# A change to a kernel

A Trainium2 kernel in raw Bass. Each change is traced through the code before it is run; then its result is given, and at the end why.

## The inputs

From the reference program:

~~~python
kernel_name = 'mk_perceiver_d1_seqx_r8_75bda9'
~~~

The reference program's inputs, by name, type and shape:

~~~text
x: float32 [16, 64, 128]
ctx_1024: float32 [16, 1601, 128]
L0_xattn_ln1_g: float32 [128]
L0_xattn_ln1_b: float32 [128]
L0_xattn_ln2_g: float32 [128]
L0_xattn_ln2_b: float32 [128]
L0_xattn_Wq: float32 [128, 1024]
L0_xattn_Wkv: float32 [128, 2048]
L0_xattn_Wo: float32 [1024, 128]
L0_attn_Wq: float32 [256, 128]
L0_attn_Wk: float32 [256, 128]
L0_attn_Wv: float32 [256, 128]
L0_attn_Wo: float32 [128, 256]
L0_attn_lq1: float32 [16, 8]
L0_attn_lk1: float32 [16, 8]
L0_attn_lq2: float32 [16, 8]
L0_attn_lk2: float32 [16, 8]
L0_attn_rms_scale: float32 [16]
L0_ffn_gate_w: float32 [8, 128]
L0_ffn_gate_b: float32 [8]
L0_ffn_expert_w: float32 [8, 128, 128]
L0_ffn_expert_b: float32 [8, 128]
~~~

## The kernel

This version passes the check below. Parts that the changes do not touch are left out, as marked.

~~~python
import concourse.bass as bass
from concourse import mybir
from contextlib import ExitStack
F32 = mybir.dt.float32
F16 = mybir.dt.float16
BF16 = mybir.dt.bfloat16
ALU = mybir.AluOpType
ACT = mybir.ActivationFunctionType
AX = mybir.AxisListType
B, NQ, D = 16, 64, 128
NCTX = 1601
H, DH = 16, 64
COLS = H * NQ
# ... lines 14 to 21 stand in the diff
OSCALE = 1024.0
WMAX = 32768.0
QMAX = 64.0
NPB = 4
TB = 8
SH, SD = 16, 8
NE = 8
class Turn:
    def __init__(self, off):
        self.off = off
    def plus(self, d):
        return Turn(self.off + d)
    def times(self, per, add=0):
        return per * self.off + add
class Signal:
    def __init__(self, sem, per=1, start=0):
        self.sem, self.per, self.start = sem, per, start
    def upto(self, turn, k=0):
        return turn.plus(-self.start).times(self.per, k + 1)
# ... lines 41 to 46 left out
M_ORDER += LONG[22:24]
assert sorted(M_ORDER) == sorted(LONG + SHORT)
def some(first, count):
# ... lines 50 to 66 stand in the diff
    order = []
    for u, (early, late) in enumerate(PLAN):
        order += early + ([("ol", 0), ("ol", 1)] if u == LATENTS_AT else []) + late
    return {item: n % 2 for n, item in enumerate(order)}
BANK = bank_of_items()
# ... lines 72 to 83 stand in the diff
    with es:
        def sb(name, shape, dt=F32):
            return es.enter_context(nc.sbuf_tensor(name, shape, dt))
        def sem(name, per=1, start=0):
            return Signal(es.enter_context(nc.semaphore(name)), per, start)
        ident = sb("ident", [128, 128])
        ident16 = sb("ident16", [128, 128], F16)
        ones = sb("ones", [128, 128])
        ones16 = sb("ones16", [1, 64], F16)
# ... lines 93 to 105 left out
        q_hi = [part(2048 * p, 1024, F16) for p in range(2)]
        q_lo = [part(2048 * p + 1024, 1024, F16) for p in range(2)]
        p_hi = [part(4096 + 1024 * k, 512, F16) for k in range(NPB)]
        p_lo = [part(4608 + 1024 * k, 512, F16) for k in range(NPB)]
# ... lines 110 to 117 left out
        G_lo = sb("G_lo", [128, H, 256], F16)
        WO_hi = sb("WO_hi", [128, H, 256], F16)
        WO_lo = sb("WO_lo", [128, H, 256], F16)
        wkv_sb = WO_hi[:].rearrange("p h c -> p (h c)").bitcast(F32)
        wq_sb = WO_lo[:].rearrange("p h c -> p (h c)").bitcast(F32)[:, 0:H * DH]
        amax = sb("amax", [128, 5])
        amax_of = sb("amax_of", [1, 3])
        sigma = sb("sigma", [128, 2])
# ... lines 126 to 143 stand in the diff
        sm = sb("sm", [128, 8, 16])
        stc = sb("stc", [128, TILES, 6])
        smc = sb("smc", [128, 8, TILES])
        mhalf = sb("mhalf", [128, 16])
        mx = sb("mx", [128, 8, 4])
        m16 = sb("m16", [128, 8], F16)
        xres = raw[0][:, 0:TB, :]
# ... lines 151 to 176 left out
        S = es.enter_context(nc.psum_tensor("S", [128, 4, 512], F32))
        OA = es.enter_context(nc.psum_tensor("OA", [128, 2, 512], F32))
        WW = es.enter_context(nc.psum_tensor("WW", [128, 2, 512], F32))
        W = [WW[:, k, :] for k in range(2)]
        ld_wq, ld_wk, ld_wv, ld_wo = (sem("ld_" + n) for n in ("wq", "wk", "wv", "wo"))
        ld_lk = sem("ld_lk")
# ... lines 183 to 226 left out
        s_done = sem("s_done", UNITS)
        e_done = sem("e_done", UNITS)
        lo_done = sem("lo_done", UNITS)
# ... lines 230 to 240 stand in the diff
        den_col = sem("den_col", 16)
        den_scaled = sem("den_scaled")
        den_inv = sem("den_inv")
# ... lines 244 to 250 left out
        split_hi = sem("split_hi", GROUPS)
        split = sem("split", GROUPS)
        curT = sem("curT")
        curk = sem("curk")
        m16_done = sem("m16_done")
# ... lines 256 to 264 stand in the diff
            first, last = ctx_in[b:b + 1, 0:FULL * 128, :], ctx_in[b:b + 1, FULL * 128:NCTX, :]
            sp.dma_start(raw[p][:, 0:FULL, :],
                         first.rearrange("o (p t) d -> p (o t) d", t=FULL)).then_inc(ld_raw[p].sem, 16)
            sp.dma_start(raw[p][0:REST, FULL, :],
                         last.rearrange("o p d -> p (o d)")).then_inc(ld_raw[p].sem, 16)
# ... lines 270 to 279 left out
        def wo_slice(t, g):
            first, _ = wo_heads(g)
# ... lines 282 to 309 left out
        def stats_combine(P, n, link, half=0.5, st=st, sm=sm, scale=1.0, eps=EPS):
# ... lines 311 to 326 left out
        def raw_loaded(turn):
            return 32 * (turn.off // 2) + 32
        def landed(turn):
            return turn.times(16, 16)
        def transposes(sp, turn):
            p = turn.off % 2
            def columns(t, lo, hi):
                return t[p][:, 128 * lo:128 * hi].rearrange("q (t k) -> q t k", k=128)
            if turn.off >= 2:
                sp.wait_ge(s_done.sem, s_done.upto(turn.plus(-2), LAT))
            sp.wait_ge(split_hi.sem, split_hi.upto(turn, 1))
            sp.dma_start(columns(xT_hi, 0, 8), xk_hi[p][:, 0:8], transpose=True).then_inc(xt_first.sem, 16)
            sp.wait_ge(split_hi.sem, split_hi.upto(turn, GROUPS - 1))
# ... lines 340 to 345 stand in the diff
            sp.wait_ge(den_inv.sem, den_inv.upto(turn))
            row = inv_dram[turn.off % 2]
            sp.dma_start(row.rearrange("(p j) -> p j", j=8), rinv[:]).then_inc(inv_row.sem, 16)
            sp.wait_ge(inv_row.sem, landed(turn))
            sp.dma_start(rb[:], row.rearrange("(o n) -> o n", o=1).to_broadcast([128, COLS])).then_inc(rb_in.sem, 16)
        def denominators(eng, vec, turn):
            eng.wait_ge(oa_free.sem, oa_free.upto(turn))
            eng.wait_ge(free["ol"].sem, free["ol"].upto(turn, 1))
            vec.tensor_tensor(srow[:], o_sb[0:1, 0, :], o_sb[0:1, 1, :], ALU.add).then_inc(srow_done.sem, 1)
        def normalise_outputs(eng, vec, turn):
            for k in range(2):
                cols = slice(k * HALF, (k + 1) * HALF)
# ... lines 358 to 361 left out
        def outputs_low(eng, vec, turn):
            for k in range(2):
                cols = slice(k * HALF, (k + 1) * HALF)
# ... lines 365 to 392 left out
        ex_mm, ex_bias, ex_xb, ex_scaled, ex_summed, ex_even, ex_odd, ex_out = (
            sem("ex_" + n) for n in ("mm", "bias", "xb", "scaled", "summed", "even", "odd", "out"))
        tail_pool = sem("tail_pool")
        wt_t, wt_c = sem("wt_t"), sem("wt_c")
        lam_in, lam_exp = sem("lam_in"), sem("lam_exp")
        vb_clear = sem("vb_clear")
# ... lines 399 to 405 stand in the diff
            return {TB: (), SIDES: (TB - 2, TB - 1)}.get(n, (n - 2,) if n >= 2 else ())
        def side(n):
            return Turn(n - 1)
        def early_bank(k):
            return W[k][:, 0:128 * (4 if k == 0 else EARLY - 4)]
# ... lines 411 to 416 left out
        def early_sums(dve, k):
            if k == 0:
                wait(dve, "x1t", Turn(0))
                dve.wait_ge(ld_res.sem, 16)
                dve.wait_ge(split.sem, split.upto(LAST, GROUPS - 1))
            tiles = xres[:, 4 * k:min(4 * k + 4, EARLY), :].rearrange("p t d -> p (t d)")
            return nc.vector.tensor_tensor(tiles, early_bank(k), tiles, ALU.add)
        def early_variances(dve, link, u):
            if u == X1_AT:
# ... lines 426 to 432 stand in the diff
                    ins = nc.vector.bn_stats(st[:, t, :], xres[:, t, :])
                link(ins)
                stats_combine(128, EARLY, link).then_inc(var_rdy.sem, 1)
        def early_columns(pe):
            wait(pe, "h", Turn(0))
            for k in range(2):
                for t in range(4 * k, min(4 * k + 4, EARLY)):
                    ins = nc.tensor.transpose(W[k][:, 128 * (t % 4):128 * (t % 4) + 128], hn[:, t, :], ident[:])
            ins.then_inc(ta["ht"].sem, 1)
        def early_columns_out(act):
            wait(act, "ht", Turn(0))
            act.wait_ge(pv_done.sem, pv_done.upto(LAST.plus(-1), TILES - 1))
# ... lines 445 to 461 left out
        def ln_statistics(link, k):
# ... lines 463 to 465 left out
            nc.vector.tensor_scalar(ln[:, k, 2:3], ln[:, k, 1:2], EPS, None, ALU.add).then_inc(ta["var"].sem, 1)
# ... lines 467 to 487 left out
        def lambdas_scalar(act):
            act.wait_ge(lam_in.sem, 1)
            nc.scalar.activation(lexp[:], lsum[:], ACT.Exp).then_inc(lam_exp.sem, 1)
# ... lines 491 to 507 left out
        def small_weights_tensor(pe, g):
# ... lines 509 to 521 left out
            if g == 2:
                pe.wait_ge(free["q"].sem, free["q"].upto(Turn(0), 3))
# ... lines 524 to 543 left out
        def first(turn):
# ... lines 545 to 565 left out
        def tail_vector(dve, link):
            def maxima(t, k):
                dve.wait_ge(ta["scores"].sem, ta["scores"].upto(t, k))
                src = S[:, 2 * k:2 * k + 2, :].rearrange("p g (k m) -> p (g k) m", m=64)
                nc.vector.tensor_reduce(amx[:, 16 * k:16 * k + 16], src, AX.X, ALU.max).then_inc(ta["max"].sem, 1)
# ... lines 571 to 576 left out
            def combine(t):
# ... lines 578 to 591 left out
                nc.vector.tensor_tensor(Ob[:].rearrange("p (h d) -> p h d", h=SH), v[:, :, 0, :], v[:, :, 1, :],
                                        ALU.add).then_inc(ta["ob"].sem, 1)
# ... lines 594 to 625 left out
            def gating(g):
                lo, n = GATES[g][0], len(GATES[g])
# ... lines 628 to 636 left out
                def first_choice():
                    largest(L(0), L(1), L(2), 0, 1)
                    nc.vector.tensor_tensor(L(8), L(0), bc(G1(0), NE), ALU.subtract).then_inc(ta["gexp_in"].sem, 1)
# ... lines 640 to 752 left out
        def tail_scalar(act, outputs, latent_outputs, outputs_high, projected):
            def exp(t, k):
                act.wait_ge(ta["shifted"].sem, ta["shifted"].upto(t, k))
                e = E[t.off % 2][:, 2 * k:2 * k + 2].rearrange("p g c k n -> p (g c k n)")
                nc.scalar.activation(e, e, ACT.Exp, scale=SD ** -0.5).then_inc(ta["exp"].sem, 1)
# ... lines 758 to 773 left out
            def gate_exponentials(g):
                wait(act, "gexp_in", Turn(g))
                lo, n = GATES[g][0], len(GATES[g])
                nc.scalar.activation(lg[:, 9, lo:lo + n, :], lg[:, 8, lo:lo + n, :], ACT.Exp).then_inc(ta["gexp"].sem, 1)
# ... lines 778 to 835 left out
        def project_values(t, dst):
            for j in range(2):
                cols = hT[:, 128 * t.off + 64 * j:128 * t.off + 64 * j + 64]
# ... lines 839 to 848 left out
        def tail_tensor(pe, side_item, weigh):
            mm = nc.tensor.matmul
# ... lines 851 to 905 left out
            def side_products(n):
                wait(pe, "side0_out", side(n))
                if n == PJ_SIDE:
                    pe.wait_ge(free["pj"].sem, free["pj"].upto(LAST))
# ... lines 910 to 941 left out
            def gate_transposes(g):
# ... lines 943 to 947 left out
                for bank, at, t, n in gate_places(g):
                    for k in range(n):
# ... lines 950 to 960 stand in the diff
                t = Turn(m)
                if m > 1:
                    side_transposes(m - 1)
                if m - 1 == PJ_SIDE:
                    side_item(("pj", 0), LAST)
# ... lines 966 to 969 left out
                if m == 0:
                    pe.wait_ge(oa_free.sem, oa_free.upto(LAST))
                    pe.wait_ge(free["ol"].sem, free["ol"].upto(LAST, 1))
# ... lines 973 to 1014 left out
        def _(sp):
# ... lines 1016 to 1027 left out
            for k, v in enumerate((lq1, lk1, lq2, lk2)):
                sp.dma_start(lv[:, k, :], v.rearrange("h (o d) -> o (h d)", o=1).to_broadcast([128, 128]))\
                  .then_inc(ld_a.sem, 16)
            with nc.allow_non_contiguous_dma(reason="one scale per row"):
                for h in range(8):
                    sp.dma_start(rmsc[16 * h:16 * h + 16, :], rms_scale.rearrange("(p o) -> p o", o=1))\
                      .then_inc(ld_a.sem, 16)
            sp.dma_start(gw_sb[:], gate_w).then_inc(ld_a.sem, 16)
# ... lines 1036 to 1054 stand in the diff
            for t in range(TB):
                done = ex_odd if t % 2 else ex_even
                sp.wait_ge(done.sem, t // 2 + 1)
# ... lines 1058 to 1060 left out
        def _(dve):
# ... lines 1062 to 1066 left out
            def statistics(turn, u):
                if u == 0:
                    dve.wait_ge(ld_raw[turn.off % 2].sem, raw_loaded(turn))
# ... lines 1070 to 1075 left out
                if u == COMBINE_AT:
# ... lines 1077 to 1082 left out
                    last = stats_combine(128, TILES, step, half=-0.5, st=stc, sm=smc)
                    last.then_inc(stats_ok.sem, 1)
            def split_high(turn, g):
# ... lines 1086 to 1089 left out
                if g == 0 and turn.off > 0:
                    dve.wait_ge(normed.sem, normed.upto(turn))
                    if turn.off >= 2:
                        dve.wait_ge(pv_done.sem, pv_done.upto(turn.plus(-2), TILES - 1))
                nc.vector.tensor_copy(token_group(xk_hi, turn, g), token_group(raw, turn, g)).then_inc(split_hi.sem, 1)
# ... lines 1095 to 1116 left out
            stats_combine(128, TB, link, scale=1.0 + EPS, eps=EPS * EPS).then_inc(var_rdy.sem, 1)
# ... lines 1118 to 1128 left out
            def statistics_next(lo, hi):
                if lo == 0:
                    dve.wait_ge(ld_raw[1].sem, raw_loaded(Turn(1)))
# ... lines 1132 to 1149 left out
            nc.vector.tensor_tensor(lT_lo[:, 0:128], lat_out(0), lT_hi[:, 0:128], ALU.subtract).then_inc(lat_lo.sem, 1)
# ... lines 1151 to 1159 left out
            nc.vector.reciprocal(sigma[:, 1:2], sigma[:, 0:1]).then_inc(sigma_rdy.sem, 1)
            dve.wait_ge(lat_hi.sem, 2)
            nc.vector.tensor_tensor(lT_lo[:, 128:B * NQ], S[:, 0:2, :].rearrange("p a n -> p (a n)")[:, 128:B * NQ],
                                    lT_hi[:, 128:B * NQ], ALU.subtract).then_inc(lat_lo.sem, 1)
            for k in range(2):
                dve.wait_ge(g_hi_rdy.sem, k + 1)
                nc.vector.scalar_tensor_tensor(chunk(G_lo, k), chunk(G, k), sigma[:, 1:2], chunk(G_hi, k),
                                               ALU.mult, ALU.subtract).then_inc(g_rdy.sem, 1)
# ... lines 1168 to 1183 left out
            def queries_low(turn, c):
                dve.wait_ge(q_hi_done.sem, q_hi_done.upto(turn, c))
                cols = slice(c * HALF, (c + 1) * HALF)
                p = turn.off % 2
                nc.vector.tensor_tensor(q_lo[p][:, cols], W[BANK[("q", c)]], q_hi[p][:, cols], ALU.subtract)\
                  .then_inc(free["q"].sem, 1)
            def maxima(turn, n):
                dve.wait_ge(pe_item["m"].sem, pe_item["m"].upto(turn, n))
# ... lines 1192 to 1194 left out
                width = 512 if c < 3 else REST + NQ
                nc.vector.tensor_reduce(mx[:, r, c:c + 1], W[BANK[("m", n)]][:, 0:width], AX.X, ALU.max)\
                  .then_inc(free["m"].sem, 1)
                if n == MAXIMA - 1:
                    dve.wait_ge(free["m"].sem, free["m"].upto(turn, n))
# ... lines 1200 to 1210 stand in the diff
                    if stats:
                        statistics(b.plus(2), u)
                    for kind, k in PLAN[u][0] + PLAN[u][1]:
                        if kind == "q" and prep:
# ... lines 1215 to 1220 stand in the diff
                    if b.off == 0 and u == 4:
                        small_weights_lambda(dve, link)
                    if b.off == 0 and u == 8:
                        lambdas_vector(dve, link)
                    if b is LAST:
                        early_variances(dve, link, u)
                    if b is LAST and u == H_AT - 2:
# ... lines 1228 to 1258 left out
            nc.vector.tensor_reduce(m16[:], mx[:], AX.X, ALU.max, negate=True).then_inc(m16_done.sem, 1)
# ... lines 1260 to 1269 left out
        def _(pool):
# ... lines 1271 to 1282 left out
            nc.gpsimd.tensor_copy(ident16[:], ident[:]).then_inc(consts.sem, 1)
# ... lines 1284 to 1288 left out
            for j in range(2):
                pool.wait_ge(consts.sem, 2 + j)
                nc.gpsimd.affine_select(out=mask[64 * j:64 * j + 64, :], in_=mask[64 * j:64 * j + 64, :],
                                        compare_op=ALU.is_ge, fill=-3e38, base=0,
                                        pattern=[[-1, NQ]], channel_multiplier=1).then_inc(consts.sem, 1)
# ... lines 1294 to 1307 left out
            def split_tokens(turn):
                for g in range(GROUPS):
                    lo, hi, f = token_group(xk_lo, turn, g), token_group(xk_hi, turn, g), token_group(raw, turn, g)
                    pool.wait_ge(split_hi.sem, split_hi.upto(turn, g))
                    nc.gpsimd.tensor_tensor(lo, f, hi, ALU.subtract).then_inc(split.sem, 1)
# ... lines 1313 to 1319 stand in the diff
                    pool.wait_ge(s_done.sem, s_done.upto(turn.plus(-2), LAT))
                nc.gpsimd.tensor_copy(cT_hi[p][:], at64(lT_hi, turn))
                nc.gpsimd.tensor_copy(cT_lo[p][:], at64(lT_lo, turn)).then_inc(curT.sem, 1)
            def current_k(turn):
# ... lines 1324 to 1337 stand in the diff
                if stats:
                    inverse_deviation_ctx(b.plus(2))
                if b is LAST:
                    inverse_deviation(pool, 1)
                if post:
# ... lines 1343 to 1376 left out
            for g in range(WO_GROUPS):
                if g == 2:
                    normalise_next(6, TILES)
                pool.wait_ge(wo_hi_done.sem, g + 1)
                nc.gpsimd.tensor_tensor(wo_slice(WO_lo, g), wo32[g % 4], wo_slice(WO_hi, g), ALU.subtract)\
                  .then_inc(wo_lo_done.sem, 1)
# ... lines 1383 to 1389 stand in the diff
            slot(Turn(B - 3))
            slot(Turn(B - 2), stats=False)
            slot(LAST, prep=False, stats=False)
            tail_gpsimd(pool)
        @block.scalar
        def _(act):
            act.dma_start(wq_sb, Wq).then_inc(ld_wq.sem, 16)
            act.dma_start(wkv_sb[:, 0:H * DH], Wkv[:, 0:H * DH]).then_inc(ld_wk.sem, 16)
            def evict(n):
                act.wait_ge(pe_w.sem, n + 1)
                if n < FOLDS:
                    hp, kind = n // 2, n % 2
                    dst = (wqT[:, hp, :], wkT[:, hp, :])[kind]
# ... lines 1403 to 1406 left out
            def normalise(turn, tiles):
# ... lines 1408 to 1410 left out
                for t in tiles:
                    r = rows_of(t)
                    ins = nc.scalar.activation(x_[0:r, t, :], x_[0:r, t, :], ACT.Identity, bias=smc[0:r, 2, t:t + 1],
                                               scale=smc[0:r, 1, t:t + 1])
# ... lines 1415 to 1420 left out
            def latents_high(k):
                act.wait_ge(lat_t.sem, k + 1)
                cols = slice(0, 128) if k == 0 else slice(128, B * NQ)
                src = lat_out(0) if k == 0 else S[:, 0:2, :].rearrange("p a n -> p (a n)")[:, cols]
                nc.scalar.copy(lT_hi[:, cols], src).then_inc(lat_hi.sem, 1)
            def map_scaled(k):
                nc.scalar.activation(chunk(G, k), chunk(G, k), ACT.Copy, scale=sigma[:, 1:2]).then_inc(g_scaled.sem, 1)
# ... lines 1428 to 1434 left out
            def output_map_out(g):
# ... lines 1436 to 1442 left out
                nc.scalar.activation(wo32[g % 4].rearrange("p h c -> p (h c)"), OA[:, g % 2, :], ACT.Copy,
                                     scale=wscale[:, 0:1]).then_inc(wo_evicted.sem, 1)
                act.wait_ge(wo_evicted.sem, g + 1)
                nc.scalar.copy(wo_slice(WO_hi, g), wo32[g % 4]).then_inc(wo_hi_done.sem, 1)
            def outputs_high(turn, k):
                act.wait_ge(o_normed.sem, o_normed.upto(turn, k))
                cols = slice(k * HALF, (k + 1) * HALF)
                nc.scalar.copy(o_hi[:, :, cols], o_sb[:, :, cols]).then_inc(o_hi_done.sem, 1)
            def queries_high(turn, c):
                act.wait_ge(pe_item["q"].sem, pe_item["q"].upto(turn, c))
                p = turn.off % 2
                nc.scalar.copy(q_hi[p][:, c * HALF:(c + 1) * HALF], W[BANK[("q", c)]]).then_inc(q_hi_done.sem, 1)
            def shift_row(turn, k):
                act.wait_ge(pe_item["mt"].sem, pe_item["mt"].upto(turn, k))
# ... lines 1457 to 1474 stand in the diff
                for k in range(2):
                    nc.scalar.copy(o_sb[:, 1, k * HALF:(k + 1) * HALF], W[BANK[("ol", k)]])\
                      .then_inc(free["ol"].sem, 1)
            def projected(turn):
                act.wait_ge(pe_item["pj"].sem, pe_item["pj"].upto(turn))
                dst = attnT[:, 64 * turn.off:64 * turn.off + 64]
                nc.scalar.activation(dst, side_out(("pj", 0), turn)[:, 0:NQ], ACT.Copy, scale=wscale[:, 1:2])\
                  .then_inc(free["pj"].sem, 1)
            def side_item(item, nxt, old, prep, post):
                kind, k = item
                if kind == "q" and prep:
                    queries_high(nxt, k)
                if kind == "mt" and prep:
                    shift_row(nxt, k)
                if kind == "pj" and post:
                    projected(old)
            def slot(b, prep=True, post=True, stats=True):
                nxt, old = b.plus(1), b.plus(-1)
                for u in range(UNITS):
# ... lines 1494 to 1496 left out
                    if b.off == 0 and u == 6:
                        lambdas_scalar(act)
# ... lines 1499 to 1504 stand in the diff
                    if u == LATENTS_AT and post:
                        latent_outputs(old)
                    if u in OUTPUTS_HIGH_AT and post:
# ... lines 1508 to 1513 stand in the diff
                        queries(act, Turn(0), W[0][:, 0:256])
                        values(act, Turn(0), W[1])
                    if b is LAST and u == KEYS1_AT:
                        queries(act, Turn(1), W[0][:, 0:256])
                    if b is LAST and u == VALUES1_AT:
                        values(act, Turn(1), W[1])
                    if stats and u in NORMALISE_AT:
                        normalise(b.plus(2), NORMALISE_AT[u])
# ... lines 1522 to 1545 left out
            nc.scalar.copy(lk[0][:], lx[:]).then_inc(lk_hi_done.sem, 1)
# ... lines 1547 to 1556 left out
        def _(pe):
            mm = nc.tensor.matmul
# ... lines 1559 to 1567 left out
            for n in range(FOLDS):
                hp, kind = n // 2, n % 2
# ... lines 1570 to 1581 left out
            for n in range(FOLDS, FOLDS + H):
# ... lines 1583 to 1585 left out
                mm(fold_bank(n), wqT[r, h // 2, :], wkT[r, h // 2, :], start=True, stop=True).then_inc(pe_w.sem, 1)
            def fold_values(k):
# ... lines 1588 to 1591 left out
                for j in range(2):
                    at = H * DH + 128 * (2 * k + j)
# ... lines 1594 to 1613 left out
            def first_maxima(n):
# ... lines 1615 to 1622 left out
                rows = q_hi[0][:, 128 * r:128 * r + 128]
# ... lines 1624 to 1636 left out
            def bank_free(item, turn):
# ... lines 1638 to 1640 left out
                if bank in last_user:
                    (kind, k), t = last_user[bank]
                    pe.wait_ge(free[kind].sem, free[kind].upto(t, k))
                last_user[bank] = (item, turn)
            def side_item(item, turn):
                kind, k = item
                w, p = side_out(item, turn), turn.off % 2
                bank_free(item, turn)
                if kind == "q":
                    if k == 0:
                        pe.wait_ge(curT.sem, curT.upto(turn))
                    for j in range(8):
                        h, c, dst = 8 * (k % 2) + j, 128 * (k // 2), w[:, 64 * j:64 * j + 64]
                        mm(dst, G_hi[:, h, c:c + 128], cT_hi[p][:], start=True, stop=False)
                        mm(dst, G_hi[:, h, c:c + 128], cT_lo[p][:], start=False, stop=False)
                        ins = mm(dst, G_lo[:, h, c:c + 128], cT_hi[p][:], start=False, stop=True)
                if kind == "m":
                    r, c = M_ORDER[k]
                    if r % 4 == 0 and c in (0, 3):
                        pe.wait_ge(q_hi_done.sem, q_hi_done.upto(turn, r // 4 + (2 if c == 3 else 0)))
                    if (r, c) == (0, 0):
                        pe.wait_ge(xt_first.sem, landed(turn))
                    if (r, c) in ((0, 2), (0, 3)):
                        pe.wait_ge(xt_second.sem, landed(turn))
                    rows = q_hi[p][:, 128 * r:128 * r + 128]
                    if c < 3:
                        ins = mm(w, rows, xT_hi[p][:, 512 * c:512 * c + 512], start=True, stop=True)
                    else:
# ... lines 1669 to 1674 stand in the diff
                        ins = mm(w[0:1, 128 * j:128 * j + 128], m16[:, 4 * k + j:4 * k + j + 1], ident16[:],
                                 start=True, stop=True)
                if kind == "pj":
                    pe.wait_ge(o_split.sem, o_split.upto(turn, 1))
                    for n in range(2 * H):
                        h, c = n // 2, n % 2
                        whi, wlo = (t_[:, h, 128 * c:128 * c + 128] for t_ in (WO_hi, WO_lo))
                        ohi, olo = (t_[:, c, 64 * h:64 * h + 64] for t_ in (o_hi, o_lo))
                        mm(w[:, 0:NQ], whi, ohi, start=n == 0, stop=False)
                        mm(w[:, 0:NQ], whi, olo, start=False, stop=False)
# ... lines 1685 to 1745 stand in the diff
                        wait(pe, "kx", Turn(1))
                        side_items(PLAN[u][1])
# ... lines 1748 to 1763 stand in the diff
                        project(Turn(0), W[0])
                        project_values(Turn(0), W[1])
                    if b is LAST and u == KEYS1_AT:
                        wait(pe, "kx", Turn(0))
                        project(Turn(1), W[0])
                    if b is LAST and u == VALUES1_AT:
                        wait(pe, "vb", Turn(0))
                        project_values(Turn(1), W[1])
# ... lines 1772 to 1822 left out
        args.append(nc.dram_tensor(name, a.shape, mybir.dt.from_np(a.dtype), kind="ExternalInput").ap())
# ... lines 1824 to 1826 left out
~~~

## The check

Each version is built for the chip and then run in the instruction-level simulator with its race detector on. The run must end, and the outputs must be finite and agree with the reference within bounds. A version can fail by a data race, a semaphore race, a deadlock, NaN or inf, wrong values, a read of memory that it has not written, or a refusal by the build. The simulator fills memory that was never written with NaN and refuses most reads of bytes that still belong to an earlier tile. The race detector takes semaphore waits and drains, with what follows from them, as order. Queue order serves between TensorE's matmuls and transposes, except in the row-tile case below; on another engine it does not order a compute instruction's write after an earlier compute instruction's read, whatever the distance. It also counts as data races, when nothing orders them, two engines on one PSUM bank and 32-partition quadrant, reads included; two matmuls from different row tiles of one tiling mode into one bank and quadrant; and two Pool instructions in which different Q7 cores both read or both write the same 16 partitions, the cores being counted from each operand's start partition. A wait on an engine's compute instruction covers its earlier compute instructions. Most reads of SBUF or PSUM bytes last written under another tensor's name are refused, padding included.

## Change 1, to the kernel above

~~~diff
--- before.py
+++ after.py
@@ -14,8 +14,11 @@
 FULL = NCTX // 128
 REST = NCTX - FULL * 128
 TILES = FULL + 1
-UNITS = TILES + 1
-LAT = TILES
+UNITS = TILES
+LAT = TILES - 1
+KEPT = REST - 1
+LEFT = FULL * 128 + KEPT
+assert KEPT + NQ == 128
 HALF = COLS // 2
 GROUPS = 4
 EPS = 1e-5
@@ -50,17 +53,16 @@
     return [("m", n) for n in range(first, first + count)]
 PLAN = [([], []),
         ([], []),
-        ([], []),
-        ([("q", 0), ("q", 1)], some(0, 1)),
-        (some(1, 2), some(3, 2)),
-        ([("q", 2), ("q", 3)], some(5, 1)),
-        (some(6, 2), some(8, 2)),
-        (some(10, 2), some(12, 2)),
-        (some(14, 2), some(16, 1)),
-        (some(17, 2), some(19, 2)),
-        (some(21, 2), some(23, 1)),
-        (some(24, 2), some(26, 2)),
-        (some(28, 2), some(30, 2)),
+        ([], [("lf", 0)]),
+        ([("q", 0), ("q", 1)], some(0, 2)),
+        (some(2, 2), some(4, 2)),
+        ([("q", 2), ("q", 3)], some(6, 1) + [("lt", 0)]),
+        (some(7, 2), some(9, 2)),
+        (some(11, 2), some(13, 2)),
+        (some(15, 2), some(17, 2)),
+        (some(19, 2), some(21, 2)),
+        (some(23, 2), some(25, 2)),
+        (some(27, 2), some(29, 3)),
         ([("mt", 0), ("mt", 1)], [("pj", 0)])]
 LATENTS_AT = 1
 def bank_of_items():
@@ -72,12 +74,15 @@
 assert BANK[("ol", 0)] != BANK[("ol", 1)]
 STATS_AT = {0: range(0, 4), 1: range(4, 7), 2: range(7, 11), 3: range(11, 13)}
 COMBINE_AT = 5
-NORMALISE_AT = {6: [0], 7: [1, 2], 8: [3, 4, 5], 9: [6], 10: [7], 11: [8, 9], 12: [10, 11], 13: [12]}
+NORMALISE_AT = {6: [0], 7: [1, 2, 3], 8: [4, 5, 6], 9: [7, 8, 9], 10: [10, 11], 11: [12]}
 RECIPROCALS_AT = 6
 OUTPUTS_HIGH_AT = {10: 0, 11: 1}
+LEFT_EXP_AT, LEFT_LOW_AT, LEFT_AT = 3, 4, 10
 PREP = ("q", "m", "mt")
-def rows_of(u):
-    return 128 if u < FULL else (REST if u == FULL else NQ)
+OWN = ("lf", "lt")
+assert BANK[("pj", 0)] == 0
+def rows_of(t):
+    return 128 if t < FULL else REST
 def perceiver(nc, x, ctx_in, ln1_g, ln1_b, ln2_g, ln2_b, Wq, Wkv, Wo, aWq, aWk, aWv, aWo,
               lq1, lk1, lq2, lk2, rms_scale, gate_w, gate_b, expert_w, expert_b, out):
     es = ExitStack()
@@ -126,18 +131,24 @@
         wscale = sb("wscale", [128, 2])
         lx = sb("lx", [128, TB, D])
         lk = [sb(f"lk{k}", [128, TB, D], F16) for k in range(2)]
-        lk_odd = [sb(f"lk_odd{k}", [NQ, TB, D], F16) for k in range(2)]
+        lk_even = [sb(f"lk_even{k}", [128, TB, D], F16) for k in range(2)]
         lT_hi = sb("lT_hi", [128, B * NQ], F16)
         lT_lo = sb("lT_lo", [128, B * NQ], F16)
         cT_hi = [sb(f"cT_hi{p}", [128, NQ], F16) for p in range(2)]
         cT_lo = [sb(f"cT_lo{p}", [128, NQ], F16) for p in range(2)]
-        ck_hi = [sb(f"ck_hi{p}", [NQ, D], F16) for p in range(2)]
-        ck_lo = [sb(f"ck_lo{p}", [NQ, D], F16) for p in range(2)]
+        ck_hi = [sb(f"ck_hi{p}", [128, D], F16) for p in range(2)]
+        ck_lo = [sb(f"ck_lo{p}", [128, D], F16) for p in range(2)]
         raw = [sb(f"raw{p}", [128, TILES, D]) for p in range(2)]
         xk = [sb(f"xk{p}", [128, 2, TILES, D], F16) for p in range(2)]
         xk_hi, xk_lo = ([xk[p][:, k] for p in range(2)] for k in range(2))
-        xT_hi = [sb(f"xT_hi{p}", [128, TILES * 128], F16) for p in range(2)]
-        xT_lo = [sb(f"xT_lo{p}", [128, TILES * 128], F16) for p in range(2)]
+        xT = [sb(f"xT{p}", [128, 2, TILES * 128], F16) for p in range(2)]
+        xT_hi, xT_lo = ([xT[p][:, k] for p in range(2)] for k in range(2))
+        left_s = sb("left_s", [128, 8])
+        left_e = sb("left_e", [128, 8])
+        left_p = sb("left_p", [128, 16], F16)
+        left_pT = sb("left_pT", [16, 128], F16)
+        left_row = sb("left_row", [3, COLS], F16)
+        left_x = [sb(f"left_x{p}", [3, D], F16) for p in range(2)]
         srow = sb("srow", [1, COLS])
         attnT = sb("attnT", [128, B * NQ])
         st = sb("st", [128, 16, 6])
@@ -230,11 +241,17 @@
         pv_done = sem("pv_done", UNITS)
         oa_free = sem("oa_free")
         pe_item = {k: sem("pe_" + k, n) for k, n in
-                   (("q", 4), ("mt", 2), ("pj", 1))}
+                   (("q", 4), ("mt", 2), ("pj", 1), ("lf", 1), ("lt", 1))}
         pe_item["m"] = sem("pe_m", MAXIMA, 1)
         q_hi_done = sem("q_hi_done", 4)
         free = {"q": sem("q_lo_done", 4), "m": sem("m_reduced", MAXIMA, 1),
-                "mt": sem("m_row", 2), "ol": sem("ol_copied", 2), "pj": sem("pj_copied", 1)}
+                "mt": sem("m_row", 2), "ol": sem("ol_copied", 2), "pj": sem("pj_copied", 1),
+                "lf": sem("left_summed"), "lt": sem("left_turned")}
+        left_exp = sem("left_exp")
+        left_low = sem("left_low")
+        left_row_in = sem("left_row_in")
+        left_x_in = [sem(f"left_x_in{p}") for p in range(2)]
+        x1_read = sem("x1_read")
         xt_first = sem("xt_first", 16)
         xt_second = sem("xt_second", 16)
         xt_low = sem("xt_low", 16)
@@ -256,9 +273,10 @@
         srow_done = sem("srow_done")
         dve_step = sem("dve_step", 4)
         def pbuf(turn, u):
-            return (2 * (turn.off % 2) + u) % NPB
-        def score_bank(u, half):
-            return S[:, 2 * (u % 2) + half, :]
+            return turn.times(UNITS, u) % NPB
+        def score_banks(turn, u):
+            k = 2 * (turn.times(UNITS, u) % 2)
+            return S[:, k:k + 2, :]
         def load_raw(sp, turn):
             p = turn.off % 2
             b = turn.times(1)
@@ -340,6 +358,19 @@
             sp.dma_start(columns(xT_hi, 8, TILES), xk_hi[p][:, 8:TILES], transpose=True).then_inc(xt_second.sem, 16)
             sp.wait_ge(split.sem, split.upto(turn, GROUPS - 1))
             sp.dma_start(columns(xT_lo, 0, TILES), xk_lo[p][:], transpose=True).then_inc(xt_low.sem, 16)
+        def left_columns(sp, turn):
+            p = turn.off % 2
+            if turn.off >= 2:
+                sp.wait_ge(pv_done.sem, pv_done.upto(turn.plus(-2), LEFT_AT - 1))
+            sp.dma_start(left_x[p][0:2, :], xk[p][KEPT:REST, :, FULL, :]).then_inc(left_x_in[p].sem, 16)
+            sp.dma_start(left_x[p][2:3, :], xk_hi[p][KEPT:REST, FULL, :]).then_inc(left_x_in[p].sem, 16)
+        def left_rows(sp, turn):
+            sp.wait_ge(free["lt"].sem, free["lt"].upto(turn))
+            if turn.off > 0:
+                sp.wait_ge(pv_done.sem, pv_done.upto(turn.plus(-1), LEFT_AT - 1))
+            for k, first in enumerate((0, 0, 8)):
+                sp.dma_start(left_row[k:k + 1, :].rearrange("o (r n) -> o r n", n=128), left_pT[first:first + 8, :])\
+                  .then_inc(left_row_in.sem, 16)
         def inverse_rows(sp, turn):
             sp.wait_ge(srow_done.sem, srow_done.upto(turn))
             sp.dma_start(rcol[:], srow[:].rearrange("o (p j) -> o p j", j=8)).then_inc(den_col.sem, 16)
@@ -399,7 +430,7 @@
         LAST = Turn(B - 1)
         LAST_OUT = {("pj", 0): OA[:, 1, :]}
         EARLY = TB - 1
-        X1_AT, H_AT, TILE0_AT, KEYS1_AT, VALUES1_AT = 2, 8, 10, 11, 12
+        X1_AT, H_AT, TILE0_AT, KEYS1_AT, VALUES1_AT = 2, 8, 9, 10, 11
         PJ_SIDE, X1_SIDE, H_SIDE, SIDES = 2, 3, 4, TB + 1
         GATES = (range(0, 5), range(5, TB))
         def h2_tiles(n):
@@ -426,7 +457,8 @@
                 early_sums(dve, 0)
                 link(early_sums(dve, 1))
             if u == X1_AT + 1:
-                for t in range(5):
+                nc.vector.bn_stats(st[:, 0, :], xres[:, 0, :]).then_inc(x1_read.sem, 1)
+                for t in range(1, 5):
                     nc.vector.bn_stats(st[:, t, :], xres[:, t, :])
             if u == X1_AT + 2:
                 for t in range(5, EARLY):
@@ -950,11 +982,11 @@
                         ins = nc.tensor.transpose(W[bank][0:NE, at + 128 * k:at + 128 * k + 128], lg[:, 7, t + k, :],
                                                   ident[:])
                 ins.then_inc(ta["gates_t"].sem, 1)
-            pe.wait_ge(lo_done.sem, lo_done.upto(LAST, TILES - 1))
+            pe.wait_ge(lo_done.sem, lo_done.upto(LAST, LAT - 1))
             self_scores(Turn(0), 0)
             pe.wait_ge(lo_done.sem, lo_done.upto(LAST, LAT))
             self_scores(Turn(0), 1)
-            weigh(LAST, TILES - 1)
+            weigh(LAST, LAT - 1)
             wait(pe, "vb", Turn(1))
             weigh(LAST, LAT)
             for m in range(TB):
@@ -1036,19 +1068,22 @@
             sp.dma_start(gbias[:], gate_b.rearrange("(o e) -> o e", o=1).to_broadcast([128, NE])).then_inc(ld_a.sem, 16)
             sp.dma_start(eb[:], expert_b).then_inc(ld_a.sem, 16)
             transposes(sp, Turn(0))
+            left_columns(sp, Turn(0))
             load_raw(sp, Turn(2))
             sp.wait_ge(lk_done.sem, 1)
             for k in range(2):
-                sp.dma_start(lk_odd[k][:], lk[k][NQ:128]).then_inc(ld_lk.sem, 16)
+                sp.dma_start(lk_even[k][NQ:128], lk[k][0:NQ]).then_inc(ld_lk.sem, 16)
             for b in range(B):
                 if b + 1 < B:
                     transposes(sp, Turn(b + 1))
+                    left_columns(sp, Turn(b + 1))
                 if b + 3 < B:
                     load_raw(sp, Turn(b + 3))
                 if b + 3 == B:
                     sp.dma_start(xres[:], x.rearrange("(t j) q d -> (j q) t d", j=2)).then_inc(ld_res.sem, 16)
                 if b > 0:
                     inverse_rows(sp, Turn(b - 1))
+                left_rows(sp, Turn(b))
             inverse_rows(sp, LAST)
             sp.wait_ge(free["pj"].sem, free["pj"].upto(LAST))
             sp.dma_start(ew[:], expert_w.rearrange("e d o -> d e o")).then_inc(ld_ew.sem, 16)
@@ -1200,11 +1235,18 @@
                     dve.wait_ge(pe_item["mt"].sem, pe_item["mt"].upto(turn.plus(-1), 1))
                     nc.vector.tensor_reduce(m16[:], mx[:], AX.X, ALU.max, negate=True).then_inc(m16_done.sem, 1)
             def low_part(turn, u):
-                r, k = rows_of(u), pbuf(turn, u)
+                k = pbuf(turn, u)
                 dve.wait_ge(e_done.sem, e_done.upto(turn, u))
-                src = S[0:r, 2 * (u % 2):2 * (u % 2) + 2, :].rearrange("p a n -> p (a n)")
-                nc.vector.tensor_tensor(p_lo[k][0:r, :], src, p_hi[k][0:r, :], ALU.subtract)\
-                  .then_inc(lo_done.sem, 1)
+                src = score_banks(turn, u).rearrange("p a n -> p (a n)")
+                nc.vector.tensor_tensor(p_lo[k], src, p_hi[k], ALU.subtract).then_inc(lo_done.sem, 1)
+            def left_scores(turn):
+                dve.wait_ge(pe_item["lf"].sem, pe_item["lf"].upto(turn))
+                parts = W[BANK[("lf", 0)]][:, 0:32].rearrange("p (r c) -> p r c", c=4)[:, :, 0:3]
+                nc.vector.tensor_reduce(left_s[:], parts, AX.X, ALU.add).then_inc(free["lf"].sem, 1)
+            def left_low_part(turn):
+                dve.wait_ge(left_exp.sem, left_exp.upto(turn))
+                nc.vector.tensor_tensor(left_p[:, 8:16], left_e[:], left_p[:, 0:8], ALU.subtract)\
+                  .then_inc(left_low.sem, 1)
             def slot(b, prep=True, post=True, stats=True):
                 nxt = b.plus(1)
                 for u in range(UNITS):
@@ -1215,6 +1257,10 @@
                             queries_low(nxt, k)
                         if kind == "m" and prep:
                             maxima(nxt, k)
+                        if kind == "lf":
+                            left_scores(b)
+                    if u == LEFT_LOW_AT:
+                        left_low_part(b)
                     if u == RECIPROCALS_AT and post:
                         reciprocals(dve, b.plus(-1))
                     low_part(b, u)
@@ -1313,7 +1359,7 @@
             def at64(t, turn):
                 return t[:, 64 * turn.off:64 * turn.off + 64]
             def at_batch(k, turn):
-                return lk_odd[k][:, turn.off // 2, :] if turn.off % 2 else lk[k][0:NQ, turn.off // 2, :]
+                return (lk if turn.off % 2 else lk_even)[k][NQ:128, turn.off // 2, :]
             def current_T(turn):
                 p = turn.off % 2
                 if turn.off >= 2:
@@ -1324,14 +1370,18 @@
                 p = turn.off % 2
                 if turn.off >= 2:
                     pool.wait_ge(pv_done.sem, pv_done.upto(turn.plus(-2), LAT))
-                if turn.off == 1:
+                if turn.off == 0:
                     pool.wait_ge(ld_lk.sem, 32)
-                nc.gpsimd.tensor_copy(ck_hi[p][:], at_batch(0, turn))
-                nc.gpsimd.tensor_copy(ck_lo[p][:], at_batch(1, turn)).then_inc(curk.sem, 1)
+                pool.wait_ge(split.sem, split.upto(turn if turn.off else Turn(1), GROUPS - 1))
+                nc.gpsimd.tensor_copy(ck_hi[p][NQ:128], at_batch(0, turn))
+                nc.gpsimd.tensor_copy(ck_lo[p][NQ:128], at_batch(1, turn)).then_inc(curk.sem, 1)
+                pool.wait_ge(curk.sem, curk.upto(turn))
             def slot(b, prep=True, post=True, stats=True):
                 if prep:
                     current_T(b.plus(1))
                     split_tokens(b.plus(1))
+                    if b.off == 0:
+                        current_k(b)
                     current_k(b.plus(1))
                 if post:
                     denominators(pool, nc.gpsimd, b.plus(-1))
@@ -1383,7 +1433,6 @@
             pool.wait_ge(lk_hi_done.sem, 1)
             nc.gpsimd.tensor_tensor(lk[1][:], lx[:], lk[0][:], ALU.subtract).then_inc(lk_done.sem, 1)
             pool.wait_ge(lk_done.sem, 1)
-            current_k(Turn(0))
             slot(Turn(0), post=False)
             for b in range(1, B - 3):
                 slot(Turn(b))
@@ -1457,18 +1506,26 @@
                 nc.scalar.copy(q_hi[turn.off % 2][0:1, k * HALF:(k + 1) * HALF], W[BANK[("mt", k)]][0:1, :])\
                   .then_inc(free["mt"].sem, 1)
             def exponentials_high(turn, u):
-                r, k = rows_of(u), pbuf(turn, u)
+                k = pbuf(turn, u)
                 act.wait_ge(s_done.sem, s_done.upto(turn, u))
                 if not (turn.off == 0 and u < NPB):
                     act.wait_ge(pv_done.sem, pv_done.upto(turn, u - NPB))
-                src = S[0:r, 2 * (u % 2):2 * (u % 2) + 2, :].rearrange("p a n -> p (a n)")
-                nc.scalar.activation(p_hi[k][0:r, :], src, ACT.Exp, scale=sigma[0:r, 0:1])
+                src = score_banks(turn, u).rearrange("p a n -> p (a n)")
+                nc.scalar.activation(p_hi[k], src, ACT.Exp, scale=sigma[:, 0:1])
             def exponentials_full(turn, u):
-                r = rows_of(u)
-                src = S[0:r, 2 * (u % 2):2 * (u % 2) + 2, :].rearrange("p a n -> p (a n)")
-                nc.scalar.activation(src, src, ACT.Exp, scale=sigma[0:r, 0:1]).then_inc(e_done.sem, 1)
+                src = score_banks(turn, u).rearrange("p a n -> p (a n)")
+                nc.scalar.activation(src, src, ACT.Exp, scale=sigma[:, 0:1]).then_inc(e_done.sem, 1)
+            def left_exponentials(turn):
+                act.wait_ge(free["lf"].sem, free["lf"].upto(turn))
+                nc.scalar.activation(left_p[:, 0:8], left_s[:], ACT.Exp, scale=sigma[:, 0:1])
+                nc.scalar.activation(left_e[:], left_s[:], ACT.Exp, scale=sigma[:, 0:1]).then_inc(left_exp.sem, 1)
+            def left_turned(turn):
+                act.wait_ge(pe_item["lt"].sem, pe_item["lt"].upto(turn))
+                if turn.off > 0:
+                    act.wait_ge(left_row_in.sem, turn.times(48))
+                nc.scalar.copy(left_pT[:], W[BANK[("lt", 0)]][0:16, 0:128]).then_inc(free["lt"].sem, 1)
             def outputs(turn):
-                act.wait_ge(pv_done.sem, pv_done.upto(turn, TILES - 1))
+                act.wait_ge(pv_done.sem, pv_done.upto(turn, LAT))
                 nc.scalar.copy(o_sb[:, 0, :], OA[:].rearrange("p a n -> p (a n)")).then_inc(oa_free.sem, 1)
             def latent_outputs(turn):
                 act.wait_ge(pv_done.sem, pv_done.upto(turn, LAT))
@@ -1499,6 +1556,8 @@
                     exponentials_high(b, u)
                     for item in early:
                         side_item(item, nxt, old, prep, post)
+                    if u == LEFT_EXP_AT:
+                        left_exponentials(b)
                     exponentials_full(b, u)
                     if u == 0 and post:
                         outputs(old)
@@ -1508,6 +1567,8 @@
                         outputs_high(old, OUTPUTS_HIGH_AT[u])
                     for item in late:
                         side_item(item, nxt, old, prep, post)
+                        if item[0] == "lt":
+                            left_turned(b)
                     if b is LAST and u == H_AT:
                         early_columns_out(act)
                     if b is LAST and u == TILE0_AT:
@@ -1669,6 +1730,17 @@
                         mm(w[:, 0:REST], rows, xT_hi[p][:, 1536:1536 + REST], start=True, stop=True)
                         ins = mm(w[:, REST:REST + NQ], q_hi[p][:, COLS + 128 * r:COLS + 128 * r + 128], cT_hi[p][:],
                                  start=True, stop=True)
+                if kind == "lf":
+                    for r in range(8):
+                        rows = slice(128 * r, 128 * r + 128)
+                        mm(w[:, 4 * r:4 * r + 2], q_hi[p][:, rows], xT[p][:, :, LEFT], start=True, stop=True)
+                        ins = mm(w[:, 4 * r + 2:4 * r + 3], q_lo[p][:, rows], xT_hi[p][:, LEFT:LEFT + 1],
+                                 start=True, stop=True)
+                if kind == "lt":
+                    pe.wait_ge(left_low.sem, left_low.upto(turn))
+                    if turn is LAST:
+                        pe.wait_ge(x1_read.sem, 1)
+                    ins = mm(w[0:16, 0:128], left_p[:], ident16[:], start=True, stop=True)
                 if kind == "mt":
                     pe.wait_ge(m16_done.sem, m16_done.upto(turn))
                     for j in range(4):
@@ -1685,61 +1757,84 @@
                         ins = mm(w[:, 0:NQ], wlo, ohi, start=False, stop=n == 2 * H - 1)
                 ins.then_inc(pe_item[kind].sem, 1)
             def scores(turn, u):
-                p, r = turn.off % 2, rows_of(u)
+                p = turn.off % 2
                 if not (turn.off == 0 and u < 2):
                     pe.wait_ge(lo_done.sem, lo_done.upto(turn, u - 2))
                 if u == 0:
                     pe.wait_ge(free["mt"].sem, free["mt"].upto(turn, 1))
                     pe.wait_ge(free["q"].sem, free["q"].upto(turn, 3))
                     pe.wait_ge(xt_low.sem, landed(turn))
+                banks = score_banks(turn, u)
                 if u < LAT:
-                    hi, lo, qc = xT_hi[p][:, 128 * u:128 * u + r], xT_lo[p][:, 128 * u:128 * u + r], 0
+                    at = slice(128 * u, 128 * u + 128)
+                    keys_of = [(slice(0, 128), xT_hi[p][:, at], xT_lo[p][:, at], 0)]
                 else:
-                    hi, lo, qc = cT_hi[p][:], cT_lo[p][:], COLS
-                cols = [slice(qc + HALF * k, qc + HALF * k + HALF) for k in range(2)]
+                    at = slice(128 * u, 128 * u + KEPT)
+                    keys_of = [(slice(0, KEPT), xT_hi[p][:, at], xT_lo[p][:, at], 0),
+                               (slice(KEPT, 128), cT_hi[p][:], cT_lo[p][:], COLS)]
+                def cols(first, k):
+                    return slice(first + HALF * k, first + HALF * k + HALF)
                 for k in range(2):
-                    mm(score_bank(u, k)[0:r], hi, q_hi[p][:, cols[k]], start=True, stop=False)
+                    for r, hi, lo, qc in keys_of:
+                        mm(banks[r, k, :], hi, q_hi[p][:, cols(qc, k)], start=True, stop=False)
                 for k in range(2):
-                    mm(score_bank(u, k)[0:r], hi, q_lo[p][:, cols[k]], start=False, stop=False)
+                    for r, hi, lo, qc in keys_of:
+                        mm(banks[r, k, :], hi, q_lo[p][:, cols(qc, k)], start=False, stop=False)
                 if u == LAT:
                     for k in range(2):
-                        mm(score_bank(u, k)[0:r], ones16[:], q_hi[p][0:1, HALF * k:HALF * k + HALF],
-                           start=False, stop=False)
+                        mm(banks[KEPT:128, k, :], ones16[:], q_hi[p][0:1, cols(0, k)], start=False, stop=False)
                 for k in range(2):
-                    ins = mm(score_bank(u, k)[0:r], lo, q_hi[p][:, cols[k]], start=False, stop=True)
+                    for r, hi, lo, qc in keys_of:
+                        ins = mm(banks[r, k, :], lo, q_hi[p][:, cols(qc, k)], start=False, stop=True)
                 ins.then_inc(s_done.sem, 1)
             def weigh(turn, u):
-                p, r, kb = turn.off % 2, rows_of(u), pbuf(turn, u)
+                p, kb = turn.off % 2, pbuf(turn, u)
                 pe.wait_ge(lo_done.sem, lo_done.upto(turn, u))
                 if u == 0 and turn.off > 0:
                     pe.wait_ge(oa_free.sem, oa_free.upto(turn.plus(-1)))
+                first, last = u == 0, u == LAT
+                outs = [OA[:, k, :] for k in range(2)]
                 if u < LAT:
-                    hi, lo, first, last = xk_hi[p][0:r, u, :], xk_lo[p][0:r, u, :], u == 0, u == TILES - 1
-                    dst = [OA[:, k, :] for k in range(2)]
+                    parts = [(slice(0, 128), xk_hi[p][:, u, :], xk_lo[p][:, u, :], outs, first, last)]
                 else:
                     pe.wait_ge(curk.sem, curk.upto(turn))
-                    hi, lo, first, last = ck_hi[p][:], ck_lo[p][:], True, True
                     for k in range(2):
                         bank_free(("ol", k), turn)
-                    dst = [W[BANK[("ol", k)]] for k in range(2)]
+                    tok, own = slice(0, KEPT), slice(KEPT, 128)
+                    parts = [(tok, xk_hi[p][tok, u, :], xk_lo[p][tok, u, :], outs, first, last),
+                             (own, ck_hi[p][own], ck_lo[p][own], [W[BANK[("ol", k)]] for k in range(2)], True, True)]
                 ph, pl = p_hi[kb], p_lo[kb]
                 cols = [slice(HALF * k, HALF * k + HALF) for k in range(2)]
                 for k in range(2):
-                    mm(dst[k], hi, ph[0:r, cols[k]], start=first, stop=False)
+                    for r, hi, lo, dst, first, last in parts:
+                        mm(dst[k], hi, ph[r, cols[k]], start=first, stop=False)
                 for k in range(2):
-                    mm(dst[k], hi, pl[0:r, cols[k]], start=False, stop=False)
+                    for r, hi, lo, dst, first, last in parts:
+                        mm(dst[k], hi, pl[r, cols[k]], start=False, stop=False)
                 for k in range(2):
-                    ins = mm(dst[k], lo, ph[0:r, cols[k]], start=False, stop=last)
+                    for r, hi, lo, dst, first, last in parts:
+                        ins = mm(dst[k], lo, ph[r, cols[k]], start=False, stop=last)
                 ins.then_inc(pv_done.sem, 1)
+            def weigh_left(turn):
+                pe.wait_ge(left_x_in[turn.off % 2].sem, raw_loaded(turn))
+                pe.wait_ge(left_row_in.sem, turn.times(48, 48))
+                for k in range(2):
+                    mm(OA[:, k, :], left_x[turn.off % 2][:], left_row[:, HALF * k:HALF * k + HALF],
+                       start=False, stop=False)
             def slot(b, prep=True, post=True):
                 nxt, old = b.plus(1), b.plus(-1)
                 def side_items(items):
                     for item in items:
-                        if item[0] in PREP and prep:
-                            side_item(item, nxt)
-                        if item[0] not in PREP and post:
+                        if item[0] in OWN:
+                            side_item(item, b)
+                        elif item[0] in PREP:
+                            if prep:
+                                side_item(item, nxt)
+                        elif post:
                             side_item(item, old)
                 for u in range(UNITS):
+                    if post and u == LATENTS_AT:
+                        weigh(old, LAT)
                     scores(b, u)
                     side_items(PLAN[u][0])
                     if b is LAST and u == LAT:
@@ -1748,16 +1843,18 @@
                     if u >= 2:
                         weigh(b, u - 2)
                     elif post and u == 0:
-                        weigh(old, TILES - 1)
-                    elif post and u == LATENTS_AT:
-                        weigh(old, LAT)
+                        weigh(old, LAT - 1)
+                    if u == LEFT_AT:
+                        weigh_left(b)
                     if not (b is LAST and u == LAT):
                         side_items(PLAN[u][1])
                     if b is LAST and u == X1_AT:
                         pe.wait_ge(free["pj"].sem, free["pj"].upto(Turn(2 * EARLY - 1)))
                         pe.wait_ge(free["ol"].sem, free["ol"].upto(LAST.plus(-1), 1))
+                        pe.wait_ge(free["lf"].sem, free["lf"].upto(LAST))
                         early_x1(pe)
                     if b is LAST and u == H_AT:
+                        pe.wait_ge(free["lt"].sem, free["lt"].upto(LAST))
                         early_columns(pe)
                     if b is LAST and u == TILE0_AT:
                         wait(pe, "hcopy", Turn(0))
~~~

### Trace

1. Hunks in order.
 - Constants: `UNITS` 13, `LAT` 12, `KEPT` 64, `LEFT` 1600.
 - `PLAN` gains `lf` (u=2) and `lt` (u=5); maxima are regrouped. `NORMALISE_AT`, `LEFT_*`, `OWN` and `rows_of` change.
 - SBUF: `lk_even`, `ck_*` of 128 rows, joint `xT`, and `left_s/e/p/pT/row/x`.
 - Semaphores: `lf`, `lt`, `left_exp`, `left_low`, `left_row_in`, `left_x_in`, `x1_read`.
 - `pbuf` and `score_banks` use the running unit number.
 - SP: `left_columns`, `left_rows`, and the `lk_even` DMAs.
 - Tail: positions 9, 10, 11; `bn_stats` 0 increments `x1_read`; waits renamed.
 - DVE: full-row `low_part`, `left_scores`, `left_low_part`.
 - Pool: `current_k` on partitions 64..127, turn 0 moved into slot 0.
 - ACT: full-row exponentials, `left_exponentials`, `left_turned`; `outputs` waits for `LAT`.
 - PE: `lf`, `lt`, merged `scores`/`weigh`, `weigh_left`, and `weigh(old, LAT)` before `scores(b, 1)`.

2. Plan counts. The `some` groups are 2,2,2,1,2,2,2,2,2,2,2,2,2,2,2,3 = 32, covering m0..m31. Order numbers: ol0 0, ol1 1, lf 2, q0 3, q1 4, m0..m5 5..10, q2 11, q3 12, m6 13, lt 14, m7 15, m31 39, mt 40 and 41, pj 42. So lf, lt and pj are in bank 0 and the assert on pj holds. Could one of m0..m5 be a c=3 item that needs q2, which PE has not issued? Most of `M_ORDER` is left out; m5 is the one item newly placed ahead of q2. The printed lines show no such item.

3. Buffers. Turn 0 units are 0..12, turn 1 starts at 13 (pbuf 1, banks 2:4), LAST at 195. `exponentials_high` waits for `pv_done` of unit number minus 4; PE weighs ..., (old,11) at u=0, (old,12) at u=1, (b,0) at u=2, which is strictly sequential. `scores(b,0)` waits `lo_done.upto(b,-2)`, the unit with the same bank parity. LAST: unit 206 is banks 0:2 and 207 is banks 2:4. The tail waits `LAT - 1` before `self_scores(.., 0)` and `LAT` before `self_scores(.., 1)`, consistent with `S[:, 2 * k:2 * k + 2]`.

4. Merged scores. Tokens go to partitions 0..63 and latents to 64..127 of one bank, each with `start=True`. Does the second start clear the first's bits? The Trainium skill's PSUM page makes the zero region the bank times the quadrants written; quadrants 0,1 and 2,3 are disjoint. `ones16` (K=1) goes to 64..127, inside an open latent group. Closed.

5. Merged weigh. The tok part uses operands at partition 0 with K=64 into OA; the own part uses operands at 64 with K=64 into W. These are different row tiles, but different banks. In the slots before LAST the next writer of W passes `bank_free`, which waits for ACT's copy. `first, last` are captured in `parts` before the loops shadow them; OA starts only at u=0 and stops at `LAT`.

6. Does ACT's `outputs(old)` at u=0, waiting for `pv_done(old, LAT)`, lock with PE? PE at u=0 issues scores(b,0) and weigh(old,11); at u=1 it issues weigh(old,12) before scores(b,1). That needs lo_done(old,12), curk(old), and the bank users pj(b-2) and mt, all from slot b-1 or early Pool work. None needs `oa_free(old)`, which PE first waits for at weigh(b,0), u=2. No cycle.

7. lf arithmetic. Column 4r+0 is q_hi·x_hi, 4r+1 q_hi·x_lo, 4r+2 q_lo·x_hi; the reduce takes 0:3 of each four, so column 3 is never read. Repeated starts clear bits, not data. `LEFT`=1600 is row 64 of tile 12, present in both halves of `xT`. `scores(b,0)` has already waited for `xt_low`, `q` and `mt`. The next overwrite of xT[p] waits s_done(b,LAT), later on PE; q_hi[p] and q_lo[p] are rewritten only after q(b+2) matmuls.

8. lf/lt chain for slot b. PE u=2 lf waits free ol0 (ACT u=1); DVE u=2 `left_scores` precedes low_part(b,2), and PE reaches lf needing only lo_done(b,0). ACT u=3 waits `lf`; DVE u=4 waits `left_exp`; PE u=5 lt waits `left_low` and, by bank, q3; ACT u=5 copies. Acyclic. Rewrites of `left_p[:,0:8]` follow ACT's wait for lt(b-1) and DVE's free lf(b), which is after left_low(b-1). Columns 8:16 follow left_exp(b), hence lt(b-1). `left_s` and `left_e` are closed by the same waits.

9. left_pT and left_row. `left_p.T @ I` gives [16,128]. Rows of `left_row` are hi, hi, lo; rows of `left_x` are hi, lo, hi: the three intended products. left_pT is rewritten after `left_row_in` ≥ 48·turn: 0 for the skipped first, 48 for turn 1, 720 for turn 15, the full earlier count. left_row is rewritten after pv_done(turn-1, 9); `weigh_left` sits between weigh 8 and weigh 9, so it is covered. The DMA page warns against partial counts shared by transfers in flight; every wait here takes the full sum, and later increments follow the reader.

10. left_columns. SP has waited for all `split` of the turn, so row 64 hi and lo are written. `left_x_in[p]` is 32 per use; turn 15 needs 256, from eight uses. split_high(t+2) waits pv_done(t,12), behind weigh_left(t), which waited for the DMA. The source row of xk is therefore safe.

11. SP order: left_rows(b) stands behind inverse_rows(b-1). That needs denominators (Pool, after outputs at u=0 and latent outputs at u=1) and reciprocals at DVE u=6. PE first needs left_row at u=10, so DVE reaches u=6 first. No cycle.

12. Pool. Even turns read `lk_even[64:128]`, copied from lk[0:64]; odd turns read lk[64:128]. `ld_lk` ≥ 32 precedes the first copy. current_k waits for `split` before and for `curk` after, so Q7 core shifts from start 64 are ordered. For turn 0, split_tokens(1) is already issued. PE wants curk(0) only in slot 1.

13. LAST. early_x1 waits free lf. lt(LAST) overwrites W[0] while early sums might still read it? `x1_read` is on a bn_stats issued behind the linked early sums. early_columns waits free lt. At u=9, 10, 11 the projections keep their `hcopy`, `kx`, `vb` waits, and u=12 keeps `kx` 1. weigh(LAST,LAT) follows `vb` 1; pj(LAST) into OA[:,1] comes later.

14. Space grows by about 2.9 KiB per partition; the total cannot be formed. New operands are legal: DVE and ACT read PSUM, DMA touches SBUF only, partition starts of the compute operands are 0 and 64.

15. No fault is found. The riskiest access is lt(LAST) over the early residual sums in W[0], closed by `pe.wait_ge(x1_read.sem, 1)`; next are the hidden order of `M_ORDER` and the unseen tail. The forecast is a pass.

Verdict before the run: it passes the check (chance of passing: 80 in 100).

### Result

The version passed the check. It also gave the right result on a Trainium2 chip.

## Why change 1 passed

A near version failed with a semaphore race:

~~~text
SemaphoreRace: PE (I-6561) waits for semaphore $172 left_x_in >= 32, which can be met by SP (I-88) (incremented it to 16), SP (I-89) (incremented it to 32) and also by SP (I-101) (incremented it to 48), SP (I-102) (incremented it to 64): on hardware the wait may pass after either.
~~~

From that version to this one:

~~~diff
--- before.py
+++ after.py
@@ -251,5 +251,5 @@
         left_low = sem("left_low")
         left_row_in = sem("left_row_in")
-        left_x_in = sem("left_x_in")
+        left_x_in = [sem(f"left_x_in{p}") for p in range(2)]
         x1_read = sem("x1_read")
         xt_first = sem("xt_first", 16)
@@ -363,6 +363,6 @@
             if turn.off >= 2:
                 sp.wait_ge(pv_done.sem, pv_done.upto(turn.plus(-2), LEFT_AT - 1))
-            sp.dma_start(left_x[p][0:2, :], xk[p][KEPT:REST, :, FULL, :]).then_inc(left_x_in.sem, 16)
-            sp.dma_start(left_x[p][2:3, :], xk_hi[p][KEPT:REST, FULL, :]).then_inc(left_x_in.sem, 16)
+            sp.dma_start(left_x[p][0:2, :], xk[p][KEPT:REST, :, FULL, :]).then_inc(left_x_in[p].sem, 16)
+            sp.dma_start(left_x[p][2:3, :], xk_hi[p][KEPT:REST, FULL, :]).then_inc(left_x_in[p].sem, 16)
         def left_rows(sp, turn):
             sp.wait_ge(free["lt"].sem, free["lt"].upto(turn))
@@ -1817,5 +1817,5 @@
                 ins.then_inc(pv_done.sem, 1)
             def weigh_left(turn):
-                pe.wait_ge(left_x_in.sem, turn.times(32, 32))
+                pe.wait_ge(left_x_in[turn.off % 2].sem, raw_loaded(turn))
                 pe.wait_ge(left_row_in.sem, turn.times(48, 48))
                 for k in range(2):
~~~

The weakest place is the pair of `left_x` transfers. SP issues `left_columns(sp, Turn(0))` and `left_columns(sp, Turn(1))` with nothing between them that waits for `weigh_left` of turn 0 or for the `left_x` transfers of turn 0. The `pv_done` gate starts at `turn.off >= 2` and looks two turns back.

With one `left_x_in`, four increments of 16 could be outstanding at PE's wait for 32. The message names I-88 and I-89 reaching 32 and I-101 and I-102 reaching 64. These are likely turns 0 and 1. The message states the rule, and the Trainium skill's DMA page gives the mechanism: engine completions of a later DMA can fill the count while an earlier one has not landed.

Here `left_x_in = [sem(f"left_x_in{p}") for p in range(2)]` gives each buffer its own count, and PE waits `raw_loaded(turn)`: 32 for turns 0 and 1, 256 for turn 15. Two DMAs still share each semaphore, but the wait takes their whole sum. The next increment on the same parity is two turns later, behind `pv_done.upto(turn.plus(-2), LEFT_AT - 1)`, which is unit 9. PE issues `weigh_left` after unit 8 and before unit 9, so that gate follows PE's wait.

`left_row_in` may stay single, because `left_rows` waits for unit 9 of the previous turn, after that turn's reader. The chip run gave the right result.

The trace in hindsight. The forecast was right. Steps 9 and 10 decided it. Step 10 counted `left_x_in[p]` correctly, 32 per use and 256 at turn 15, but never quoted the `pv_done` gate that keeps turn t+2 behind PE's wait, nor why one semaphore would fail; step 9 gave that argument only for `left_row_in`.
Step 8, "needing only lo_done(b,0)": `weigh(b, 0)` stands before lf at u=2 and also waits `oa_free` of turn b-1.
Step 14, "about 2.9 KiB": 32+32+32+256+2048+512 = 2912 bytes, 2.84 KiB.
Step 2 rested on the left-out `M_ORDER`, step 13 on left-out tail lines, step 14 on an unformed total. The pass settles that m5 may precede q2 and that the space suffices.

To carry over. When DMAs into alternating buffers share a semaphore, find the gate before the next increment of that same semaphore and check that it lies behind the consumer's wait or behind the increments which that wait counts. A gate two turns back protects one semaphore per parity, not one shared by both.
